# A change to a kernel

A Trainium2 kernel in raw Bass. Each change is traced through the code before it is run; then its result is given, and at the end why.

## The inputs

From the reference program:

~~~python
kernel_name = 'mk_decoder_postln_d1_seqx_r8_51a411'
~~~

The reference program's inputs, by name, type and shape:

~~~text
x: float32 [4, 256, 256]
ctx_512: float32 [4, 256, 64]
L0_attn_Wq: float32 [256, 256]
L0_attn_Wk: float32 [256, 64]
L0_attn_Wv: float32 [256, 64]
L0_attn_Wo: float32 [256, 256]
L0_xattn_W0: float32 [8, 64, 32]
L0_xattn_a_self0: float32 [8, 32]
L0_xattn_a_neigh0: float32 [8, 32]
L0_xattn_b0: float32 [8, 32]
L0_xattn_W1: float32 [8, 256, 32]
L0_xattn_a_self1: float32 [8, 32]
L0_xattn_a_neigh1: float32 [8, 32]
L0_xattn_b1: float32 [8, 32]
L0_ffn_gate_w: float32 [256, 8]
L0_ffn_gate_b: float32 [8]
L0_ffn_w1: float32 [8, 256, 1024]
L0_ffn_b1: float32 [8, 1024]
L0_ffn_w2: float32 [8, 1024, 256]
L0_ffn_b2: float32 [8, 256]
~~~

## The kernel

This version passes the check below. Parts that the changes do not touch are left out, as marked.

~~~python
from contextlib import ExitStack
import concourse.bass as bass
from concourse import mybir
F32 = mybir.dt.float32
BF16 = mybir.dt.bfloat16
F16 = mybir.dt.float16
U32 = mybir.dt.uint32
I32 = mybir.dt.int32
ALU = mybir.AluOpType
ACT = mybir.ActivationFunctionType
AX = mybir.AxisListType
P = 128
B, S, D = 4, 256, 256
N = B * S
# ... lines 15 to 17 left out
GH, GO, FIN = 8, 32, 64
# ... lines 19 to 31 left out
LAYERS = ((0, 0), (1, 0), (0, 1), (1, 1), (2, 0), (3, 0), (2, 1), (3, 1))
# ... lines 33 to 49 left out
def bc(ap, axis, n):
    a = ap.unsqueeze(axis)
    shape = list(a.shape)
    shape[axis] = n
    return a.to_broadcast(shape)
# ... lines 55 to 72 left out
def decoder_layer(nc, t, out):
    with ExitStack() as ctx:
        def sb(name, shape, dt=F32):
            return ctx.enter_context(nc.sbuf_tensor(name, shape, dt))
        def sem(name):
            return ctx.enter_context(nc.semaphore(name))
        ps = ctx.enter_context(nc.psum_tensor("ps", [P, 8, 512], F32))
        SB, EB, PB, OB, MB = (0, 1), (2, 3), (4, 5), 6, 7
        PROJ = (4, 2)
        w1 = sb("w1", [P, E, 2, F])
        w2 = sb("w2", [P, E, 8, D])
# ... lines 84 to 108 left out
        wq = carve([P, 2, 256])
        wk = carve([P, 2, 64])
# ... lines 111 to 116 left out
        qp = carve([P, B, 3, 2, S], BF16)
        kp = carve([32, B, 3, 2, S], BF16)
        carve = carver(w2[:, 2:E].rearrange("p e k f -> p (e k f)"))
        QS = carve([P, 2, 16, S], BF16)
# ... lines 121 to 167 left out
        before = sb("before", [P, P], BF16)
        ones_b = sb("ones_b", [P, P], BF16)
        KS = sb("KS", [P, 2, 2, 4, S], BF16)
# ... lines 171 to 197 left out
        x2T = KS[:, 0, :, :, :].rearrange("p a g n -> p (a g n)").bitcast(F32)[:, 0:2 * S].rearrange("p (a n) -> p a n", a=2)
        W1now = [KS[:, :, :, :, :].rearrange("p b a g n -> p (b a g n)").bitcast(F16), work[:, 6144:8192].bitcast(F16)]
# ... lines 200 to 222 left out
        tiles_e = sb("tiles_e", [P, E])
        base_e = sb("base_e", [P, E])
        end_e = sb("end_e", [P, E])
        tcl = sb("tcl", [P, TILES])
        te = sb("te", [P, TILES])
        tb = sb("tb", [P, TILES])
        trow = sb("trow", [P, TILES])
        last = sb("last", [P, 1])
        tab = sb("tab", [P, 2 * TILES + E], I32)
        padf = sb("padf", [P, E])
        zero = sb("zero", [P, ROW])
        selc = sb("selc", [16, E + 1])
        b1T = sb("b1T", [P, E * 8])
        qd = nc.dram_tensor("q_parts", (B, 2, 3, 8, 16, S), BF16, kind="Internal").ap()
        kd = nc.dram_tensor("k_parts", (B, 2, 3, 8, 4, S), BF16, kind="Internal").ap()
        xd = nc.dram_tensor("x_rows", (E * SLOT_ROWS, ROW), F32, kind="Internal").ap()
        yd = nc.dram_tensor("y_rows", (3 * N + P, D), F32, kind="Internal").ap()
        ld_x0 = sem("ld_x0")
        ld_const, ld_x, ld_w, ld_gat = (sem(n) for n in ("ld_const", "ld_x", "ld_w", "ld_gat"))
# ... lines 242 to 247 stand in the diff
        vw_ready = sem("vw_ready")
# ... lines 249 to 256 stand in the diff
        mt_full, mt_free = sem("mt_full"), sem("mt_free")
        feat_full, feat_in = sem("feat_full"), sem("feat_in")
        z_turned, z_read = sem("z_turned"), sem("z_read")
        t_full, t_free = sem("t_full"), sem("t_free")
        pv_done = sem("pv_done")
        o_full, o_free = sem("o_full"), sem("o_free")
        wo_ready, x1_ready = sem("wo_ready"), sem("x1_ready")
        var_ready, rstd_ready = sem("var_ready"), sem("rstd_ready")
        wa_ready = sem("wa_ready")
        pt_full, pt_copied = sem("pt_full"), sem("pt_copied")
        sn_full, sn_read, nT_full, nT_read = (sem(n) for n in ("sn_full", "sn_read", "nT_full", "nT_read"))
        nparts_ready = sem("nparts_ready")
        nb_full, nb_fifth, slope_done = sem("nb_full"), sem("nb_fifth"), sem("slope_done")
        masked = sem("masked")
        p_ready, recip_ready, p_scaled = (sem(n) for n in ("p_ready", "recip_ready", "p_scaled"))
        agg_done = sem("agg_done")
        zneg, zexp, z_drained = sem("zneg"), sem("zexp"), sem("z_drained")
        h_ready = sem("h_ready")
        x2_ready = sem("x2_ready")
# ... lines 276 to 305 left out
        def route_bank(b):
            return (OB, SB[0])[b % 2]
        def s_bank(b, k):
            return (EB if b == 1 else SB)[k % 2]
# ... lines 310 to 343 left out
        def _(sp):
            xT_rows = t["xT"].rearrange("(k p) n -> p k n", p=P)
            sp.dma_start(xT[:, :, 0:S], xT_rows[:, :, 0:S]).then_inc(ld_x0, 16)
            sp.dma_start(wq[:, :, :], t["wq"].rearrange("(k p) n -> p k n", p=P)).then_inc(ld_x0, 16)
            sp.dma_start(wk[:, :, :], t["wk"].rearrange("(k p) n -> p k n", p=P)).then_inc(ld_x0, 16)
            sp.dma_start(xT[:, :, S:N], xT_rows[:, :, S:N]).then_inc(ld_x, 16)
            sp.dma_start(wv[:, :, :], t["wv"].rearrange("(k p) n -> p k n", p=P)).then_inc(ld_x, 16)
            x_tok = t["x"].rearrange("(b t p) d -> b p t d", b=B, p=P)
            for b in range(2):
                sp.dma_start(x_sb[:, b], x_tok[b]).then_inc(x_in1[b], 16)
            sp.dma_start(wo[:, :, :], t["wo"].rearrange("(k p) n -> p k n", p=P)).then_inc(ld_w, 16)
            sp.dma_start(ctxT[:, :], t["ctxT"]).then_inc(ld_gat, 16)
            sp.dma_start(w0[:, :], t["w0"]).then_inc(ld_gat, 16)
            sp.dma_start(w1g[:, :, :], t["w1g"].rearrange("(k p) n -> p k n", p=P)).then_inc(ld_gat, 16)
            sp.dma_start(bT[:, :, :], t["bT"]).then_inc(ld_gat, 16)
            sp.dma_start(gw[:, :, :], t["gw"].rearrange("(k p) n -> p k n", p=P)).then_inc(rt_in, 16)
            sp.dma_start(gb[:, :], t["gb"].partition_broadcast(P)).then_inc(rt_in, 16)
            sp.dma_start(rowc[:, :], t["rowc"].partition_broadcast(P)).then_inc(rt_in, 16)
            sp.dma_start(selc[:, :], t["selc"]).then_inc(rt_in, 16)
            sp.dma_start(b1T[:, :], t["b1T"]).then_inc(rt_in, 16)
            for i in range(4):
                sp.dma_start(avec[:, i, :], t["avec"][i, :].partition_broadcast(P)).then_inc(ld_gat, 16)
            def parts(c):
                sp.wait_ge(rem_a, 4 * (c + 1))
                sp.wait_ge(part_a, 4 * (c + 1))
# ... lines 369 to 394 stand in the diff
                    for part in range(MAX_ROWS):
                        r = 64 * par + DATA_ROWS + part
                        q0 = 32 * par + 16 * part
                        sp.dma_start(QS[r:r + 1, b % 2, :, :], mT[q0:q0 + 16, b % 2, :]).then_inc(maxrows_in[b], 16)
            w1_rows = t["w1"].rearrange("e (k p) f -> e p k f", p=P)
            w2_rows = t["w2"].rearrange("e (k p) d -> e p k d", p=P)
            parts(0)
            sp.wait_ge(ones_ready, 2)
            sp.wait_ge(queries_clear, 1)
            stacks(0)
            parts(1)
            stacks(1)
            max_rows(0)
            parts(2)
            parts(3)
            def w1_load(e):
                wait(sp, w1_split, e - 1)
                sp.dma_start(w1raw[:, e % 2], w1_rows[e]).then_inc(w1_in[e % 2], 16)
            def x_load(b):
# ... lines 414 to 426 left out
            sp.wait_ge(x1_ready, B)
            for e in range(E - 2):
                sp.dma_start(w2raw(e), w2_rows[e]).then_inc(w2_in[e], 16)
            sp.wait_ge(x2_ready, B)
# ... lines 431 to 434 left out
            sp.wait_ge(scattered, 16 * 4 * B)
# ... lines 436 to 455 left out
            step(2, 0)
            with sp.Fori(1, 9) as i:
                step(2 * i + 1, 1)
                step(2 * i + 2, 0)
            step(19, 1)
            step(20, 0)
            load_w1(22, 0)
            sp.wait_ge(y_stored[0], 8 * (TILES + 1))
            sp.wait_ge(y_stored[1], 8 * (TILES - 1))
            sp.wait_ge(y_full, TILES)
            y_tok = yd[0:2 * N, :].rearrange("(k t p) d -> p k t d", k=2, p=P)
            for part in range(4):
                for k in range(2):
                    sp.dma_start(yg[:, 2 * part:2 * part + 2, k, :], y_tok[:, k, 2 * part:2 * part + 2, :]
                                 ).then_inc(gathered[part], 16)
            out_rows = out.rearrange("(t p) d -> p t d", p=P)
            for part in range(4):
                sp.wait_ge(out_ready, part + 1)
                sp.dma_start(out_rows[:, 2 * part:2 * part + 2, :], outs[:, 2 * part:2 * part + 2, :]).then_inc(stored, 16)
# ... lines 475 to 480 stand in the diff
                nc.gpsimd.memset(KS[64 * par + 32:64 * par + 64, :, par, :, :], 1.0).then_inc(ones_ready, 1)
            pool.wait_ge(ones_ready, 2)
            nc.gpsimd.memset(VW[:, :, :, :], 0.0).then_inc(ones_ready, 1)
            nc.gpsimd.memset(ones_w[:, :, :], 0.0).then_inc(ones_ready, 1)
            pool.wait_ge(ones_ready, 4)
            for c in range(4):
                nc.gpsimd.memset(ones_w[:, c, DK * c:DK * c + DK], 1.0).then_inc(vw_ready, 1)
            nc.gpsimd.memset(mhalf[:, :], -0.5).then_inc(pool_step, 1)
            pool.wait_ge(ld_const, 16 * 7)
            nc.gpsimd.tensor_copy(ident_b[:, :], ident[:, :]).then_inc(consts_ready, 1)
            nc.gpsimd.tensor_copy(maskS[:, :], cmask[:, 0, :]).then_inc(consts_ready, 1)
            nc.gpsimd.tensor_copy(maskT[:, :], cmask[:, 1, :]).then_inc(consts_ready, 1)
            nc.gpsimd.tensor_copy(before[:, :], umat[:, :]).then_inc(consts_ready, 1)
            nc.gpsimd.memset(delta[:, :, :].rearrange("p h n -> p (h n)").bitcast(U32), 0).then_inc(consts_ready, 1)
# ... lines 495 to 501 stand in the diff
            pool.wait_ge(ids_ready, 2)
            nc.gpsimd.tensor_copy(zero[:, D:D + 1], ids[:, T:T + 1]).then_inc(zero_ready, 1)
            nc.gpsimd.tensor_copy(x2e[:, :, D:D + 1], ids[:, 0:T].unsqueeze(2)).then_inc(ids_ready, 1)
            pool.wait_ge(ids_ready, 3)
            steps = [1]
            def inverse_root(k, n, at):
                at = slice(at, at + n)
                pool.wait_ge(var_ready, k + 1)
                nc.gpsimd.tensor_scalar(vare[:, at], mv[:, at, 1], EPS, None, ALU.add).then_inc(pool_step, 1)
                steps[0] += 1
                pool.wait_ge(pool_step, steps[0])
                nc.gpsimd.tensor_tensor(rstd[:, at], vare[:, at], mhalf[:, at], ALU.pow).then_inc(rstd_ready, 1)
            def windows(b):
                if b >= 2:
                    pool.wait_ge(pv_done, HKV * (b - 1))
                for c in range(4):
                    nc.gpsimd.tensor_copy(VW[:, b % 2, c::4, DK * c:DK * c + DK],
                                          V[:, 2 * b:2 * b + 2].rearrange("p t g d -> p (t g) d")[:, c::4, :]
                                          ).then_inc(vw_ready, 1)
# ... lines 521 to 552 left out
            pool.wait_ge(x2_ready, B)
            nc.gpsimd.memset(sel[:, :, :], 0.0).then_inc(sel_clear, 1)
            nc.gpsimd.memset(brow[:, :], 0.0).then_inc(sel_clear, 1)
            for b in range(2, B):
# ... lines 557 to 589 left out
            for part in range(4):
                inverse_root(2 * B + part, 2, 2 * part)
        @block.scalar
        def _(act):
# ... lines 594 to 600 left out
            def split(c):
                for part in range(2):
                    for kind, dst in enumerate((qp[:, c], kp[:, c])):
                        if part == 0:
# ... lines 605 to 607 left out
                        nc.scalar.activation(dst[:, part], rot[0:(P, 32)[kind], kind], ACT.Copy).then_inc(part_a, 1)
# ... lines 609 to 615 left out
            def exps(b, g, units=range(SLOTS)):
                for u in units:
# ... lines 618 to 621 left out
                    nc.scalar.activation(PT[:, g % 2, u, :], ps[:, SB[k % 2], :], ACT.Exp,
                                         scale=SCALE).then_inc(t_free, 1)
            def copy_maxima(b):
                act.wait_ge(mt_full, b + 1)
                nc.scalar.activation(mT[:, b % 2, :], ps[0:64, pb_bank("mt", b), 0:S // 2].bitcast(BF16), ACT.Copy).then_inc(mt_free, 1)
            def fifth(j):
                act.wait_ge(nb_full, j + 1)
                nc.scalar.activation(nfifth[:, j % 2].rearrange("p a j -> p (a j)"), ps[:, EB[j % 2], :], ACT.Copy,
                                     scale=0.2).then_inc(nb_fifth, 1)
            def gexp(n):
                act.wait_ge(masked, n + 1)
                for i in range(2):
                    ins = nc.scalar.activation(es[:, n % RING, i, :], es[:, n % RING, i, :], ACT.Exp, scale=-1.0,
                                               bias=mx[:, n % RING, i:i + 1],
                                               accum_out=psums[:, n % RING, i:i + 1])
                ins.then_inc(p_ready, 1)
            def pt_copy(n):
                act.wait_ge(pt_full, n + 1)
                if n >= 6:
                    act.wait_ge(agg_done, (n // 2 - 3) // 2 + 1)
                nc.scalar.activation(PTg[:, n // 2 % 3, :, :, n % 2, :], ps[:, pb_bank("p", n), :].rearrange(
                    "p (h j i) -> p h j i", h=2, j=2), ACT.Copy).then_inc(pt_copied, 1)
# ... lines 644 to 653 stand in the diff
                act.wait_ge(w2_in[e], 16)
                act.wait_ge(w1_split, E)
                if 2 <= e < E:
                    act.wait_ge(w2_low, e - 1)
                    act.wait_ge(w2_high, e - 1)
                nc.scalar.activation(W2[:, e, :, 0, :], w2raw(e), ACT.Copy, scale=UP).then_inc(w2_high, 1)
            def steps():
                for k in range(STEPS):
                    li, r = divmod(k, 8)
                    slots = at_step(T_STEP, k)
                    if 1 <= k <= UNITS:
                        gexp(k - 1)
                    if r in (1, 3, 5) and k + 1 < UNITS:
                        fifth((k + 1) // 2)
                    for b, g, u in slots[:2]:
                        exps(b, g, [u])
                    if 0 <= k - 3 < UNITS:
                        pt_copy(k - 3)
                    for b, g, u in slots[2:]:
# ... lines 673 to 721 left out
            copy_x2(B - 1)
            route_exp(B - 1)
# ... lines 724 to 731 left out
            def gelu_tile(n, par):
                e = act.value_load(tab[0:1, bass.ds(n, 1)], min_val=0, max_val=E - 1)
                for half in range(2):
                    cols = slice(512 * half, 512 * half + 512)
                    act.wait_ge(h_full, 2 * n + half + 1)
                    wait(act, gl_done, 2 * n + half - 1)
                    for f in range(4 * half, 4 * half + 4):
                        ins = nc.scalar.activation(hid[:, P * f:P * f + P], ps[:, 2 + 2 * par + half, P * (f % 4):P * (f % 4) + P],
                                                   ACT.Gelu_apprx_tanh, bias=b1T[:, bass.ds(e * 8 + f, 1)], scale=1.0 / UP)
                    ins.then_inc(g_done, 1)
                    act.wait_ge(g_done, 2 * n + half + 1)
                    wait(act, y_full, n - 1)
                    nc.scalar.activation(gp[:, par, 0, 4 * half:4 * half + 4, :].rearrange("p k n -> p (k n)"), hid[:, cols],
# ... lines 745 to 752 left out
        def _(dve):
# ... lines 754 to 758 left out
            nc.vector.memset(QS[:, :, :, :].rearrange("p b h n -> p (b h n)").bitcast(U32), 0).then_inc(queries_clear, 1)
            dve.wait_ge(ld_const, 16 * 7)
            def rotate(c):
                kinds = ((P, ropeq, qp[:, c]), (32, ropek, kp[:, c]))
                dve.wait_ge(proj_ready, c + 1)
                for kind, (rows, table, dst) in enumerate(kinds):
                    src = ps[0:rows, PROJ[c % 2] + kind, :].rearrange("p (e n) -> p e n", e=2)
                    c_, s_, r_ = rc[0:rows, kind], rs[0:rows, kind], rot[0:rows, kind]
                    link(nc.vector.tensor_tensor(c_, src, bc(table[0:rows, 0, :], 1, 2), ALU.mult))
                    link(nc.vector.tensor_tensor(s_, src, bc(table[0:rows, 1, :], 1, 2), ALU.mult))
                    nc.vector.tensor_tensor(r_[:, 0], c_[:, 0], s_[:, 1], ALU.subtract)
                    nc.vector.tensor_tensor(r_[:, 1], s_[:, 0], c_[:, 1], ALU.add).then_inc(rot_done, 1)
                for part in range(2):
                    for kind, (rows, table, dst) in enumerate(kinds):
                        r_ = rot[0:rows, kind]
                        dve.wait_ge(part_a, 4 * c + 2 * part + kind + 1)
                        nc.vector.tensor_tensor(r_ if part == 0 else dst[:, 2], r_, dst[:, part], ALU.subtract
                                                ).then_inc(rem_a, 1)
                        if part == 0:
                            dve.wait_ge(rem_a, 4 * c + kind + 1)
            rotate(0)
            rotate(1)
            rotate(2)
            def fold(nth):
                L, k, i = (0, 0, nth) if nth < 2 else (1, nth // 2 - 1, nth % 2)
                rows = FIN if L == 0 else P
                w = w0[:, :] if L == 0 else w1g[:, k, :]
                o = wa0[:, 8 * i:8 * i + 8] if L == 0 else wa1[:, k, 8 * i:8 * i + 8]
                if nth:
                    dve.wait_ge(wa_ready, nth)
                link(nc.vector.tensor_tensor(watmp[0:rows, :], w, avec[0:rows, 2 * L + i, :], ALU.mult))
                nc.vector.tensor_reduce(o, watmp[0:rows, :].rearrange("p (h o) -> p h o", h=GH), AX.X, ALU.add
                                        ).then_inc(wa_ready, 1)
            def low_w1(e):
                dve.wait_ge(w1_high, e + 1)
                nc.vector.scalar_tensor_tensor(out=W1[:, e, :, 1, :], in0=w1raw[:, e % 2], scalar=UP, in1=W1[:, e, :, 0, :],
                                               op0=ALU.mult, op1=ALU.subtract).then_inc(w1_split, 1)
            def low_w2(e):
                dve.wait_ge(w2_high, e + 1)
# ... lines 798 to 804 stand in the diff
                    if u == 0:
                        o, w = mneg[:, 0, par, 4 * gg:4 * gg + 4], 4
                    else:
                        o, w = mneg[:, 1, par, 4 * gg + 2 * u - 2:4 * gg + 2 * u], 2
                    nc.vector.tensor_reduce(o, ps[:, s_bank(b, k), :].rearrange("p (h j) -> p h j", h=w), AX.X,
                                            ALU.max, negate=True).then_inc(s_free, 1)
            def maxima_parts(b):
                dve.wait_ge(s_free, (b + 1) * HKV * SLOTS)
                if b >= 1:
                    dve.wait_ge(mt_full, b)
                link(nc.vector.tensor_copy(mb[:, :, :, 0, :], mneg[:, :, :, :]))
                nc.vector.tensor_tensor(mb[:, :, :, 1, :], mneg[:, :, :, :], mb[:, :, :, 0, :], ALU.subtract
                                        ).then_inc(mparts, 1)
            def normalise(b, half):
                dve.wait_ge(pv_done, HKV * b + 4 * half + 4)
                link(nc.vector.reciprocal(orv[:, :], ps[:, OB, S:2 * S]))
                nc.vector.tensor_tensor(attnT[:, half, :], ps[:, OB, 0:S], orv[:, :], ALU.mult).then_inc(o_free, 1)
            def norm_in(src, at, n=2):
                for i in range(n):
# ... lines 824 to 845 left out
            def graph_out(b):
                dve.wait_ge(z_turned, b + 1)
                rows = x2[:, 2 * b:2 * b + 2, :]
                z = ps[:, pb_bank("z", LAYERS.index((b, 1))), :].rearrange("p (a d) -> p a d", a=2)
                nc.vector.tensor_tensor(rows, z, x1[:, b % 3], ALU.add).then_inc(z_read, 1)
                dve.wait_ge(z_read, b + 1)
                norm_in(rows, 2)
            def graph_norm(b):
                rows = x2[:, 2 * b:2 * b + 2, :]
                norm_out(norm_x2(b), rows, rows, 2).then_inc(x2_ready, 1)
                dve.wait_ge(x2_ready, b + 1)
            def sn_parts(li):
                dve.wait_ge(sn_full, li + 1)
                sn = ps[:, pb_bank("sn", li), 0:32].rearrange("p (t s h) -> p t s h", t=2, s=2)
                wait(dve, masked, 8 * (li - 1))
                wait(dve, nT_full, li)
                nc.vector.tensor_scalar(sself[:, li % 2], sn[:, :, 0, :], -0.8, None, ALU.mult)
                link(nc.vector.tensor_copy(nparts[:, :, 0, :], sn[:, :, 1, :]))
                nc.vector.tensor_tensor(nrest[:, :, :], sn[:, :, 1, :], nparts[:, :, 0, :], ALU.subtract).then_inc(sn_read, 1)
                dve.wait_ge(sn_read, li + 1)
                link(nc.vector.tensor_copy(nparts[:, :, 1, :], nrest[:, :, :]))
                nc.vector.tensor_tensor(nparts[:, :, 2, :], nrest[:, :, :], nparts[:, :, 1, :], ALU.subtract
                                        ).then_inc(nparts_ready, 1)
            def n_turned(li):
# ... lines 870 to 876 stand in the diff
                b = LAYERS[li][0]
                dve.wait_ge(nb_fifth, n // 2 + 1)
                wait(dve, pt_full, n - RING + 1)
                for i in range(2):
                    ins = nc.vector.scalar_tensor_tensor(
                        out=es[:, n % RING, i, :], in0=ps[:, EB[n // 2 % 2], S * i:S * i + S],
                        scalar=sself[:, li % 2, it, 2 * hp + i:2 * hp + i + 1], in1=nfifth[:, n // 2 % 2, i, :],
                        op0=ALU.add, op1=ALU.min)
                ins.then_inc(slope_done, 1)
                dve.wait_ge(slope_done, n + 1)
                for i in range(2):
                    ins = nc.vector.tensor_tensor_reduce(
                        out=es[:, n % RING, i, :], in0=es[:, n % RING, i, :], in1=Mt[:, b % 2, it, :], scale=1.0,
                        scalar=3.0e38, op0=ALU.add, op1=ALU.min, accum_out=mx[:, n % RING, i:i + 1])
                ins.then_inc(masked, 1)
            def elu_out(li, g):
                b, L = LAYERS[li]
                dve.wait_ge(zexp, 2 * li + g + 1)
                if L == 0 and b >= 1:
# ... lines 896 to 900 left out
            def steps():
                for k in range(STEPS):
# ... lines 903 to 924 left out
                    for b, half in at_step(NORM_STEP, k):
                        normalise(b, half)
# ... lines 927 to 941 left out
            def route_logits(b):
                dve.wait_ge(logit_ready, b + 1)
                nc.vector.tensor_tensor(lg[:, :, :], ps[:, route_bank(b), 0:2 * E].rearrange("p (t e) -> p t e", t=2),
                                        bc(gb[:, :], 1, 2), ALU.add).then_inc(logits_read, 1)
                dve.wait_ge(logits_read, b + 1)
                link(nc.vector.tensor_reduce(lmax[:, :], lg[:, :, :], AX.X, ALU.max))
                link(nc.vector.tensor_tensor(lg[:, :, :], lg[:, :, :], bc(lmax[:, :], 2, E), ALU.subtract))
                nc.vector.tensor_copy(lmax[:, :], lmax[:, :]).then_inc(lexp_in, 1)
            def route_choose(b):
# ... lines 951 to 953 left out
                link(nc.vector.tensor_tensor(prob[:, :, :], prob[:, :, :], bc(lsum[:, :], 2, E), ALU.mult))
# ... lines 955 to 961 left out
                link(nc.vector.scalar_tensor_tensor(out=wk2[:, 2 * b:2 * b + 2, :], in0=top[:, :, 0:2], scalar=1.0 / UP,
                                                    in1=bc(wsum[:, :], 2, 2), op0=ALU.mult, op1=ALU.mult))
                for i in range(2):
                    link(nc.vector.tensor_tensor(oh[:, 2 * b + i], bc(iota_e, 1, 2), bc(topf[:, i, :], 2, E), ALU.is_equal))
                nc.vector.tensor_tensor(chosen[:, :, :], oh[:, 2 * b:2 * b + 2, 0, :], oh[:, 2 * b:2 * b + 2, 1, :], ALU.add).then_inc(chosen_ready, 1)
            def route_slots(b):
                dve.wait_ge(rank_ready, b + 1)
                link(nc.vector.tensor_tensor(pos[:, :, :], ps[:, route_bank(b), 0:2 * E].rearrange("p (t e) -> p t e", t=2),
                                             bc(run[:, :], 1, 2), ALU.add))
                nc.vector.tensor_tensor(run[:, :], run[:, :], ps[:, route_bank(b), 2 * E:3 * E], ALU.add).then_inc(ranks_read, 1)
                link(nc.vector.tensor_tensor(pos[:, :, :], pos[:, :, :], bc(stride_e, 1, 2), ALU.add))
                for i in range(2):
                    link(nc.vector.tensor_tensor(ohp[:, i], oh[:, 2 * b + i], bc(pos[:, i, :], 1, 2), ALU.mult))
# ... lines 975 to 978 left out
            def tables():
                link(nc.vector.tensor_tensor(big[:, 0:E, :], bc(run[:, :], 2, E), bc(tile_j, 1, E), ALU.is_gt))
                link(nc.vector.tensor_reduce(tiles_e[:, :], big[:, 0:E, :], AX.X, ALU.add))
                link(nc.vector.tensor_tensor(big[:, 0:E, :], lower, bc(tiles_e[:, :], 1, E), ALU.mult))
# ... lines 983 to 986 left out
                link(nc.vector.tensor_tensor(big[:, :, :], bc(tcl[:, :], 2, E), bc(end_e[:, :], 1, TILES), ALU.is_ge))
                link(nc.vector.tensor_reduce(te[:, :], big[:, :, :], AX.X, ALU.add))
                link(nc.vector.tensor_tensor(big2[:, :, :], big[:, :, :], bc(tiles_e[:, :], 1, TILES), ALU.mult))
# ... lines 990 to 1020 left out
            route_choose(B - 2)
            route_logits(B - 1)
            route_slots(B - 2)
            route_choose(B - 1)
            route_slots(B - 1)
# ... lines 1026 to 1047 left out
            def low_half(n, par, half):
                g = gp[:, par, :, 4 * half:4 * half + 4, :].rearrange("p s k n -> p s (k n)")
                dve.wait_ge(gh_done, 2 * n + half + 1)
                nc.vector.tensor_tensor(g[:, 1, :], hid[:, 512 * half:512 * half + 512], g[:, 0, :], ALU.subtract
# ... lines 1052 to 1079 left out
            def combine(part):
                dve.wait_ge(gathered[part], 16 * 2)
                for k in range(2):
                    for i in range(2 * part, 2 * part + 2):
                        ins = nc.vector.scalar_tensor_tensor(out=x2[:, i, :], in0=yg[:, i, k, :], scalar=wk2[:, i, k:k + 1],
                                                             in1=x2[:, i, :], op0=ALU.mult, op1=ALU.add)
                    link(ins)
                norm_in(x2[:, 2 * part:2 * part + 2, :], 2 * part)
            def final_norm(part):
                tiles = slice(2 * part, 2 * part + 2)
                norm_out(2 * B + part, outs[:, tiles, :], x2[:, tiles, :], 2 * part).then_inc(out_ready, 1)
            for part in range(5):
                if part < 4:
                    combine(part)
                if part >= 1:
                    final_norm(part - 1)
        @block.tensor
        def _(pe):
            def project(c):
                tok = slice(S * c, S * c + S)
                wait(pe, rot_done, 2 * (c - 1))
                for kind, (w, rows) in enumerate(((wq, P), (wk, 32))):
                    for e in range(2):
                        for k in range(2):
                            ins = nc.tensor.matmul(ps[0:rows, PROJ[c % 2] + kind, S * e:S * e + S],
# ... lines 1105 to 1110 stand in the diff
            project(1)
            for tt in range(T):
                for k in range(2):
                    ins = nc.tensor.matmul(ps[:, MB, 64 * tt:64 * tt + 64], xT[:, k, 128 * tt:128 * tt + 128],
                                           wv[:, k, :], start=(k == 0), stop=(k == 1))
# ... lines 1116 to 1127 stand in the diff
                        wait(pe, t_free, b * HKV * SLOTS)
                for u in units:
                    k = (b * HKV + g) * SLOTS + u
                    if k >= 2:
                        pe.wait_ge(s_free, k - 1)
                    bank = ps[:, s_bank(b, k), :]
                    if u == 0:
                        nc.tensor.matmul(bank.rearrange("p (h j) -> p h j", h=4), maskS[:, :], bc(ident_b[:, :], 1, 4),
# ... lines 1136 to 1151 stand in the diff
                pe.wait_ge(mparts, b + 1)
                if b == 0:
                    pe.wait_ge(rot_done, 6)
                pb_wait(pe, "mt", b)
                dst = ps[0:64, pb_bank("mt", b), 0:S // 2].bitcast(BF16)
                for qt in range(2):
                    ins = nc.tensor.transpose(dst[:, 128 * qt:128 * qt + 128],
# ... lines 1159 to 1165 stand in the diff
                for u in units:
                    k = (b * HKV + g) * SLOTS + u
                    if k >= 2:
                        pe.wait_ge(t_free, k - 1)
                    bank = ps[:, SB[k % 2], :]
                    if u < 2:
                        nc.tensor.matmul(bank.rearrange("p (h j) -> p h j", h=2)[:, :, 0:128], maskT[:, :],
                                         bc(ident_b[:, :], 1, 2), start=True, stop=False, skip_group_check=True)
                        ins = nc.tensor.matmul(bank.rearrange("p (h j) -> p h j", h=2),
                                               KS[:, b % 2, par, gg, 0:128],
                                               QS[:, b % 2, 4 * gg + 2 * u:4 * gg + 2 * u + 2, :],
                                               start=False, stop=True, skip_group_check=True)
                    else:
                        nc.tensor.matmul(bank.rearrange("p (h j) -> p h j", h=4), maskT[:, :],
                                         bc(ident_b[:, :], 1, 4), start=True, stop=False, skip_group_check=True)
                        ins = nc.tensor.matmul(bank.rearrange("p (h j) -> p h j", h=4),
                                               KS[:, b % 2, par, gg, 128:256],
                                               QS[:, b % 2, 4 * gg:4 * gg + 4, 128:256],
                                               start=False, stop=True, skip_group_check=True)
                    ins.then_inc(t_full, 1)
            def values(b, g):
# ... lines 1187 to 1193 left out
                for kt in range(2):
                    for part, w in enumerate((VW[:, b % 2, kt * HKV + g, :], ones_w[:, c, :])):
                        for i in range(4):
                            pt = PT[:, g % 2, i // 2, S * (i % 2):S * (i % 2) + S] if kt == 0 else \
                                PT[:, g % 2, 2, P * i:P * i + P]
                            ins = nc.tensor.matmul(ps[32 * i:32 * i + 32, OB, S * part + P * kt:S * part + S], w, pt,
                                                   start=(c == 0 and kt == 0 and part == 0), stop=(c == 3 and kt == 1 and part == 1),
# ... lines 1201 to 1220 left out
            def self_neigh(li):
                kt, src, _, wa = layer_in(*LAYERS[li])
# ... lines 1223 to 1230 left out
            def features(li):
                kt, src, w, _ = layer_in(*LAYERS[li])
# ... lines 1233 to 1285 left out
            def steps():
                for k in range(STEPS):
# ... lines 1288 to 1295 left out
                    for units, (b, g, u) in slots[:2]:
                        units(b, g, [u])
                    for b, g in at_step(V_STEP, k):
                        values(b, g)
                    for units, (b, g, u) in slots[2:]:
                        units(b, g, [u])
# ... lines 1302 to 1316 left out
                    for b, half in at_step(NORM_STEP, k):
                        if half == 1:
# ... lines 1319 to 1328 left out
            def turn_x2(b):
                pe.wait_ge(x2_ready, b + 1)
                pe.wait_ge(x1_ready, B)
                wait(pe, ranks_read, b - 1)
                turn(ps[:, route_bank(b), :], x2[:, 2 * b:2 * b + 2, :]).then_inc(x2_turned, 1)
            def logits(b):
                pe.wait_ge(x2T_ready, b + 1)
                for i in range(2):
                    for k in range(2):
                        ins = nc.tensor.matmul(ps[:, route_bank(b), E * i:E * i + E], x2T[:, k, 128 * i:128 * i + 128], gw[:, k, :],
                                               start=(k == 0), stop=(k == 1))
                ins.then_inc(logit_ready, 1)
            def ranks(b):
                pe.wait_ge(chosen_ready, b + 1)
                pe.wait_ge(logits_read, b + 1)
                nc.tensor.matmul(ps[:, route_bank(b), 0:E], before[:, :], chosen[:, 0, :], start=True, stop=True)
                nc.tensor.matmul(ps[:, route_bank(b), E:2 * E], before[:, :], chosen[:, 1, :], start=True, stop=False)
                nc.tensor.matmul(ps[:, route_bank(b), E:2 * E], ones_b[:, :], chosen[:, 0, :], start=False, stop=True)
                nc.tensor.matmul(ps[:, route_bank(b), 2 * E:3 * E], ones_b[:, :], chosen[:, 0, :], start=True, stop=False)
                nc.tensor.matmul(ps[:, route_bank(b), 2 * E:3 * E], ones_b[:, :], chosen[:, 1, :], start=False, stop=True
                                 ).then_inc(rank_ready, 1)
# ... lines 1350 to 1355 stand in the diff
                if g >= 1:
                    values(0, g - 1)
                if g == 4:
                    pe.wait_ge(rt_in, 80)
                    pe.wait_ge(ld_gat, 16 * 8)
                    pe.wait_ge(wa_ready, 6)
                    self_neigh(0)
                    features(0)
                if g >= 3:
                    scores(1, g - 3)
                if g == 7:
                    turn_n(0)
            for g in range(6, HKV):
                scores(1, g)
            attn_proj(0)
            turn_maxima(1)
            spread_n(0)
            for g in range(2):
                scores_t(1, g)
            steps()
            turn_x2(B - 1)
            logits(B - 1)
            ranks(B - 2)
            ranks(B - 1)
# ... lines 1380 to 1389 left out
            def mm1(n, par):
# ... lines 1391 to 1393 left out
                for half in range(2):
                    wait(pe, g_done, 2 * n + half - 3)
                    for f in range(4):
                        for k in range(2):
                            for xs, ws in ((0, 0), (1, 0), (0, 1)):
                                c0 = 512 * half + P * f
                                ins = nc.tensor.matmul(ps[:, 2 + 2 * par + half, P * f:P * f + P], w[:, k, ws, c0:c0 + P],
# ... lines 1401 to 1420 left out
                mm1(n, par)
                mm2(n - 1, 1 - par, e_before)
            pe.wait_ge(w1_split, E)
            pe.wait_ge(w2_low, E)
            pe.wait_ge(brow_ready, 1)
            turn_x(0, 0)
            turn_x(1, 1)
            mm1(0, 0)
            step(1, 1)
            step(2, 0)
            tiles_of(pe, step)
            step(21, 1)
            mm1(22, 0)
            mm2(21, 1, expert(21))
            mm2(22, 0, expert(22))
def kernel(**inputs):
    import numpy as np
    import concourse.bacc as bacc
    from concourse import mybir as mb_
# ... lines 1440 to 1447 stand in the diff
    rope = np.stack([np.cos(ang), np.sin(ang)], 1).astype(f32)
    r = np.arange(P)
# ... lines 1450 to 1457 stand in the diff
        "w1g": i["xattn_W1"].transpose(1, 0, 2).reshape(D, D),
        "avec": np.stack([i["xattn_" + n].reshape(D) for n in ("a_self0", "a_neigh0", "a_self1", "a_neigh1")]),
        "bT": np.stack([i["xattn_" + n].reshape(2, P) for n in ("b0", "b1")]).transpose(2, 0, 1),
        "ident": np.eye(P, dtype=f32),
        "ids": np.concatenate([np.arange(N).reshape(T, P), 2 * N + np.arange(P)[None]]).T.astype(f32),
        "cmask": np.stack([above, above.T], 1),
        "ropeq": np.tile(np.repeat(rope, 16, 0), (2, 1, 1)),
        "ropek": np.tile(np.repeat(rope, 4, 0), (2, 1, 1)),
        "umat": (r[:, None] < r[None, :]).astype(f32),
        "gw": i["ffn_gate_w"], "gb": i["ffn_gate_b"],
        "rowc": np.concatenate([np.arange(E), np.arange(E) * SLOT_ROWS, np.arange(E) * P,
                                (np.arange(E)[None, :] < np.arange(E)[:, None]).reshape(-1), np.arange(24)]).astype(f32),
        "b1T": i["ffn_b1"].reshape(E, 8, P).transpose(2, 0, 1).reshape(P, E * 8),
        "b2": np.tile(i["ffn_b2"], (2, 1)),
        "selc": np.concatenate([np.tile(np.eye(E), (2, 1)), np.repeat([[0.0], [-1.0]], E, 0)], 1).astype(f32),
        "w1": i["ffn_w1"], "w2": i["ffn_w2"],
        "delta": -np.tile(np.eye(GH, dtype=f32), (3, 1)),
        "zeros": np.zeros((MAX_ROWS, 16 * S // 2), f32),
    }
# ... lines 1477 to 1484 left out
    return got.results[0]["out_0_dram"].reshape(B, S, D)
~~~

## The check

Each version is built for the chip and then run in the instruction-level simulator with its race detector on. The run must end, and the outputs must be finite and agree with the reference within bounds. A version can fail by a data race, a semaphore race, a deadlock, NaN or inf, wrong values, a read of memory that it has not written, or a refusal by the build. The simulator fills memory that was never written with NaN and refuses most reads of bytes that still belong to an earlier tile.

## Change 1, to the kernel above

~~~diff
--- before.py
+++ after.py
@@ -242,6 +242,7 @@
         consts_ready = sem("consts_ready")
         rows_clear, queries_clear = sem("rows_clear"), sem("queries_clear")
         ones_ready = sem("ones_ready")
+        ones_set = sem("ones_set")
         proj_ready = sem("proj_ready")
         v_ready = sem("v_ready")
         v_done = sem("v_done")
@@ -249,8 +250,8 @@
         rot_done = sem("rot_done")
         part_a = sem("part_a")
         rem_a = sem("rem_a")
-        parts_out = [sem(f"parts_out{c}") for c in range(B)]
-        stacks_in = [sem(f"stacks_in{b}") for b in range(B)]
+        parts_out = [[sem(f"parts_out{c}{par}") for par in range(2)] for c in range(B)]
+        stacks_in = [[sem(f"stacks_in{b}{par}") for par in range(2)] for b in range(B)]
         maxrows_in = [sem(f"maxrows_in{b}") for b in range(B)]
         s_full, s_free = sem("s_full"), sem("s_free")
         mparts = sem("mparts")
@@ -369,26 +370,25 @@
                 for par in range(2):
                     sp.dma_start(qd[c, par].rearrange("a (e p) h n -> (p h) (a e) n", e=2),
                                  qp[64 * par:64 * par + 64, c].rearrange("p a e n -> p (a e) n")
-                                 ).then_inc(parts_out[c], 16)
+                                 ).then_inc(parts_out[c][par], 16)
                     sp.dma_start(kd[c, par].rearrange("a (e p) h n -> (p h) (a e) n", e=2),
                                  kp[16 * par:16 * par + 16, c].rearrange("p a e n -> p (a e) n")
-                                 ).then_inc(parts_out[c], 16)
+                                 ).then_inc(parts_out[c][par], 16)
             def stacks(b):
-                sp.wait_ge(parts_out[b], 4 * 16)
                 if b >= 2:
                     sp.wait_ge(t_full, HKV * SLOTS * (b - 1))
-                for part, (j, n) in enumerate(((0, 3), (3, 2), (5, 1))):
-                    for par in range(2):
+                for par in range(2):
+                    sp.wait_ge(parts_out[b][par], 2 * 16)
+                    for part, (j, n) in enumerate(((0, 3), (3, 2), (5, 1))):
                         rows = slice(64 * par + 8 * j, 64 * par + 8 * (j + n))
                         sp.dma_start(QS[rows, b % 2, :, :].rearrange("p h n -> p (h n)"),
-                                     bc(qd[b, par, part].rearrange("p h n -> p (h n)"), 0, n)).then_inc(stacks_in[b], 16)
+                                     bc(qd[b, par, part].rearrange("p h n -> p (h n)"), 0, n)).then_inc(stacks_in[b][par], 16)
                         sp.dma_start(KS[rows, b % 2, par, :, :], kd[b, par, 0:n].rearrange("a p h n -> (a p) h n")
-                                     ).then_inc(stacks_in[b], 16)
-                if b >= 2:
-                    for par in range(2):
+                                     ).then_inc(stacks_in[b][par], 16)
+                    if b >= 2:
                         r = 64 * par + DATA_ROWS
                         sp.dma_start(QS[r:r + MAX_ROWS, b % 2, :, :].rearrange("p h n -> p (h n)").bitcast(F32), t["zeros"]
-                                     ).then_inc(stacks_in[b], 16)
+                                     ).then_inc(stacks_in[b][par], 16)
             def max_rows(b):
                 sp.wait_ge(mt_free, b + 1)
                 for par in range(2):
@@ -475,6 +475,7 @@
             sp.wait_ge(stored, 64)
         @block.gpsimd
         def _(pool):
+            nc.gpsimd.memset(ones_b[:, :], 1.0).then_inc(ones_set, 1)
             nc.gpsimd.memset(KS[:, :, :, :, :].rearrange("p b a g n -> p (b a g n)").bitcast(U32), 0).then_inc(rows_clear, 1)
             pool.wait_ge(rows_clear, 1)
             for par in range(2):
@@ -495,7 +496,6 @@
             nc.gpsimd.memset(nT[:, :, :].rearrange("p l n -> p (l n)").bitcast(U32), 0).then_inc(consts_ready, 1)
             pool.wait_ge(consts_ready, 6)
             nc.gpsimd.tensor_copy(delta[0:24, :, :], bc(delta8[:, :], 2, P)).then_inc(consts_ready, 1)
-            nc.gpsimd.memset(ones_b[:, :], 1.0).then_inc(consts_ready, 1)
             nc.gpsimd.memset(run[:, :], 0.0).then_inc(consts_ready, 1)
             nc.gpsimd.memset(mone[:, :], -1.0).then_inc(ids_ready, 1)
             nc.gpsimd.memset(zero[:, :], 0.0).then_inc(ids_ready, 1)
@@ -644,10 +644,11 @@
             def high_w1(e):
                 if e == 0:
                     for c in range(B):
-                        act.wait_ge(parts_out[c], 4 * 16)
+                        for par in range(2):
+                            act.wait_ge(parts_out[c][par], 2 * 16)
                     act.wait_ge(v_ready, 1)
                     act.wait_ge(wa_ready, 6)
-                    act.wait_ge(consts_ready, 9)
+                    act.wait_ge(consts_ready, 8)
                 act.wait_ge(w1_in[e % 2], 16 * (e // 2 + 1))
                 nc.scalar.activation(W1[:, e, :, 0, :], w1raw[:, e % 2], ACT.Copy, scale=UP).then_inc(w1_high, 1)
             def high_w2(e):
@@ -798,7 +799,7 @@
                 nc.vector.scalar_tensor_tensor(out=W2[:, e, :, 1, :], in0=w2raw(e), scalar=UP, in1=W2[:, e, :, 0, :],
                                                op0=ALU.mult, op1=ALU.subtract).then_inc(w2_low, 1)
             def maxima(b, g, units=range(SLOTS)):
-                par, gg = g % 2, g // 2
+                par, gg = g // 4, g % 4
                 for u in units:
                     k = (b * HKV + g) * SLOTS + u
                     dve.wait_ge(s_full, k + 1)
@@ -870,7 +871,7 @@
                 dve.wait_ge(nT_full, li + 1)
                 wait(dve, nb_full, 4 * (li - 1))
                 if li == 0:
-                    dve.wait_ge(consts_ready, 9)
+                    dve.wait_ge(consts_ready, 8)
                 nc.vector.tensor_copy(nT[0:24, li % 2], ps[0:24, pb_bank("nT", li), 0:S // 2].bitcast(BF16)).then_inc(nT_read, 1)
             def mask_max(n):
                 li, hp, it = unit(n)
@@ -1105,6 +1106,12 @@
                                                    w[:, k, rows * e:rows * e + rows], xT[:, k, tok],
                                                    start=(k == 0), stop=(k == 1))
                 ins.then_inc(proj_ready, 1)
+            def keep_warm(n):
+                for _ in range(n):
+                    nc.tensor.matmul(ps[:, SB[0], :].rearrange("p (h j) -> p h j", h=4), ones_b[:, :], bc(ones_b[:, :], 1, 4),
+                                     start=True, stop=True)
+            pe.wait_ge(ones_set, 1)
+            keep_warm(10)
             pe.wait_ge(ld_x0, 48)
             project(0)
             pe.wait_ge(ld_x, 32)
@@ -1116,12 +1123,15 @@
             ins.then_inc(v_ready, 1)
             project(2)
             project(3)
-            pe.wait_ge(consts_ready, 9)
+            pe.wait_ge(consts_ready, 8)
             pe.wait_ge(v_done, 1)
             def scores(b, g, units=range(SLOTS)):
-                par, gg = g % 2, g // 2
+                par, gg = g // 4, g % 4
+                rows = slice(0, 64 if b == 0 and par == 0 else P)
+                if gg == 0 and 0 in units:
+                    for half in range(2) if b > 0 and par == 0 else (par,):
+                        pe.wait_ge(stacks_in[b][half], 16 * (6 if b < 2 else 7))
                 if g == 0 and 0 in units:
-                    pe.wait_ge(stacks_in[b], 16 * (12 if b < 2 else 14))
                     if b == 1:
                         pe.wait_ge(rot_done, 2 * B)
                     else:
@@ -1136,16 +1146,16 @@
                                          start=True, stop=False, skip_group_check=True)
                         for i in range(4):
                             ins = nc.tensor.matmul(bank[:, 128 * i:128 * i + 128],
-                                                   QS[:, b % 2, 4 * gg + i, 0:128],
-                                                   KS[:, b % 2, par, gg, 0:128],
+                                                   QS[rows, b % 2, 4 * gg + i, 0:128],
+                                                   KS[rows, b % 2, par, gg, 0:128],
                                                    start=False, stop=True, skip_group_check=True)
                     else:
                         nc.tensor.matmul(bank.rearrange("p (h j) -> p h j", h=2)[:, :, 128:256], maskS[:, :],
                                          bc(ident_b[:, :], 1, 2), start=True, stop=False, skip_group_check=True)
                         for i in range(2):
                             ins = nc.tensor.matmul(bank[:, 256 * i:256 * i + 256],
-                                                   QS[:, b % 2, 4 * gg + 2 * u - 2 + i, 128:256],
-                                                   KS[:, b % 2, par, gg, 0:256],
+                                                   QS[rows, b % 2, 4 * gg + 2 * u - 2 + i, 128:256],
+                                                   KS[rows, b % 2, par, gg, 0:256],
                                                    start=False, stop=True, skip_group_check=True)
                     ins.then_inc(s_full, 1)
             def turn_maxima(b):
@@ -1159,7 +1169,7 @@
                                               mb[:, qt].rearrange("p a b h -> p (a b h)"), ident_b[:, :])
                 ins.then_inc(mt_full, 1)
             def scores_t(b, g, units=range(SLOTS)):
-                par, gg = g % 2, g // 2
+                par, gg = g // 4, g % 4
                 if g == 0 and 0 in units:
                     pe.wait_ge(maxrows_in[b], 16 * 4)
                     pe.wait_ge(s_free, (b + 1) * HKV * SLOTS)
@@ -1350,6 +1360,7 @@
             for g in range(HKV):
                 scores(0, g)
             turn_maxima(0)
+            keep_warm(8)
             for g in range(HKV + 1):
                 if g < HKV:
                     scores_t(0, g)
@@ -1440,8 +1451,8 @@
     from concourse.bass_utils import run_bass_kernel_spmd as run
     f32 = np.float32
     i = {k.replace("L0_", ""): np.asarray(v) for k, v in inputs.items()}
-    wq = i["attn_Wq"].reshape(D, 4, 2, 4, 4, 2)
-    wk = i["attn_Wk"].reshape(D, 4, 2, 4, 2)
+    wq = i["attn_Wq"].reshape(D, 2, 4, 4, 4, 2)
+    wk = i["attn_Wk"].reshape(D, 2, 4, 4, 2)
     s = np.arange(S, dtype=f32)
     theta = (f32(1.0) / f32(10000.0) ** (f32(2.0) * np.arange(DK // 2, dtype=f32) / f32(DK))).astype(f32)
     ang = (s[None, :] * theta[:, None]).astype(f32)
@@ -1450,8 +1461,8 @@
     above = np.where(r[:, None] > r[None, :], f32(-3.0e38), f32(0.0)).astype(f32)
     arrays = {
         "xT": i["x"].reshape(N, D).T, "x": i["x"].reshape(N, D), "ctxT": i["ctx_512"].reshape(N, FIN).T,
-        "wq": wq.transpose(0, 5, 2, 4, 1, 3).reshape(D, 256),
-        "wk": wk.transpose(0, 4, 2, 3, 1).reshape(D, 64),
+        "wq": wq.transpose(0, 5, 1, 4, 2, 3).reshape(D, 256),
+        "wk": wk.transpose(0, 4, 1, 3, 2).reshape(D, 64),
         "wv": i["attn_Wv"],
         "wo": i["attn_Wo"].reshape(2, 4, 4, DK, D).transpose(0, 2, 1, 3, 4).reshape(D, D),
         "w0": i["xattn_W0"].transpose(1, 0, 2).reshape(FIN, D),
~~~

### Trace

1. The diff, in order.
   - New semaphore `ones_set`.
   - `parts_out` and `stacks_in` become lists indexed by batch and `par`.
   - `parts(c)` increments `parts_out[c][par]`. `stacks(b)` loops over `par` outside, waits per `par`, and increments `stacks_in[b][par]`.
   - Pool: the `ones_b` memset moves to the front on `ones_set`, leaving `consts_ready`.
   - Scalar: `high_w1` waits on both halves, and on `consts_ready` 8.
   - Vector: `maxima` takes `par, gg = g // 4, g % 4`; `n_turned` waits for 8.
   - Tensor: `keep_warm` writes bank `SB[0]` = 0, 10 times at the start and 8 times after `turn_maxima(0)`. `scores` and `scores_t` remap `g`; `scores` slices `rows` and waits per half.
   - Host: `wq` and `wk` reshape and transpose differently.

2. Counts of the split semaphores. `parts(c)` issues one `qd` and one `kd` DMA per `par`: 32 on each `parts_out[c][par]`, and the waits are `2 * 16` = 32. `stacks(b)` issues 3 parts x 2 DMAs per `par` = 96 for b < 2, plus the zeros DMA = 112 for b >= 2. The waits are 16 * 6 = 96 and 16 * 7 = 112. Each wait needs the complete total, so no partial mix of two DMAs can meet it, which is the danger the Trainium skill's DMA page names for shared semaphores. The counts agree.

3. DRAM order. The par 0 stack DMAs read only `qd[b, 0]` and `kd[b, 0]`, written by the two DMAs behind `parts_out[b][0]`. The par 1 reads come after `parts_out[b][1]`. For b >= 2 the wait `t_full >= 24 * (b - 1)` still precedes both, so slot `b % 2` has lost its old readers. The queue issues `parts(0)` before `stacks(0)` and `parts(1)` before `stacks(1)`; no cycle arises.

4. Count of `consts_ready`. Four `tensor_copy` (`ident_b`, `maskS`, `maskT`, `before`) give 4, the `delta` memset 5, the `nT` memset 6, the copy into `delta[0:24]` 7, the `run` memset 8. Pool's own wait for 6 precedes the delta copy and never counted `ones_b`. The three printed waits for the full value are now 8, the exact total. Any wait in the left-out lines cannot be seen.

5. Who orders `ones_b` for its readers? `ones_b` has its own `sb(...)` allocation. Pool writes it first of all, and `pe.wait_ge(ones_set, 1)` precedes `keep_warm(10)`. The later reader `ranks` is on the same engine after that wait. The next Pool instruction is a memset of `KS`, another tensor, also from partition 0; here the two need no order.

6. Operands of `keep_warm`. Stationary is `ones_b` [128, 128] bf16; moving is `bc(ones_b[:, :], 1, 4)` = [128, 4, 128], 512 columns; output is bank 0 as [128, 4, 128] fp32, exactly 2 KiB. The shape matches the passing mask matmul. The output is finite (128) and has no reader.

7. First `keep_warm(10)`: does anybody touch bank 0? `project` uses `PROJ[c % 2] + kind` = 4, 5, 2, 3; the V projection uses `MB` = 7. The next bank 0 use is `scores(0, 0)` unit k = 0, on the tensor engine, with `start=True`. The Trainium skill's TensorE page states that matmuls start and end in program order, so DVE, waiting on `s_full >= 1`, reads after both.

8. Second `keep_warm(8)`: could DVE still be reducing bank 0? For b = 0, bank 0 holds even k, last k = 22, and DVE reads it under `s_free`. `turn_maxima(0)` begins with `pe.wait_ge(mparts, 1)`. `maxima_parts(0)` waits `s_free >= 24` before its copies, and only its last instruction increments `mparts`. So all 24 reductions are finished before the tensor engine continues.

9. Could the scalar engine be reading bank 0 in `copy_maxima(0)`? That bank is `pb_bank("mt", 0)`, whose body is left out. `turn_maxima` waits `rot_done >= 6` for b = 0, meaning rotation of c = 2, which used banks 4 and 5; that wait fits a bank of `PB` = (4, 5) and would be pointless for bank 0. The first `exps` of bank 0 follows `t_full`, which `scores_t(0, 0)` raises after the warm matmuls. The printed lines show no overlap.

10. The new mapping of heads. Old `wq` axes are (gg, par, i, p, e), with kv = 2*gg + par. New axes are (par, gg, i, p, e), with kv = 4*par + gg. The transpose (0, 5, 1, 4, 2, 3) yields (D, e, par, p, gg, i), the same order the old one yielded. `wk` with (0, 4, 1, 3, 2) gives (D, e, par, p, gg), again the same. For g = 5: par 1, gg 1, kv = 5. `scores`, `maxima` and `scores_t` all use `g // 4, g % 4`.

11. Do values and outputs follow? `windows` fills `VW` by natural g, with `c::4`; `wo` reshapes as (2, 4, 4, DK, D), half then c. Step g was kv g before and still is. `mneg[:, ., par, 4 * gg ...]` uses head slot 4*gg + i, and `max_rows` places 16 rows per `par` and `part` into the 16 head slots of `QS`; the layouts remain matched.

12. The rows slice. For b = 0 and g = 0..3, `rows` = 0:64. `KS` at `par` 0 is nonzero only in rows 0:64: the whole tensor is cleared, ones go to 64*par + 32 onward at that `par`, and the DMAs write `64 * par + 8 * j`. Omitting rows 64:128 drops products with zero. Meanwhile par 1 DMAs write `QS` rows 64:112 and `KS[..., par=1]`, disjoint from the reads. At g = 4 `rows` = 0:128 and `pe.wait_ge(stacks_in[0][1], 96)` covers the upper half.

13. Other batches. For b = 1, g = 0 the loop is `range(2)`, so both halves are waited for before 128-row reads; g = 4 waits half 1 again. b = 2 and 3 do the same at 112. Max rows 48:64 come from the `queries_clear` memset, or the zeros DMA; SP waits `queries_clear` and `ones_ready >= 2` before `stacks(0)`, so the tensor engine's DMA wait carries those writes too.

14. Legality of 64 rows. Both operands start at partition 0 with K = 64, an aligned position in the array. The mask matmul (K = 128) precedes it in the same bank; both cover row groups 0 and 1. The skill's PSUM collision warning concerns different row tiles of one tiling mode; here the smaller tile shares rows with the full one, and the accumulated output covers all 128 output partitions either way. The mask's bits are set on its own columns; unmasked columns of units u > 0 have clear bits and are overwritten as before.

15. `high_w1(0)` waits for both halves of all four `parts_out`, the same set of DMAs as before. There are nine extra semaphores; the total cannot be formed.

16. Weighing. No printed line yields a fault. The riskiest new access is the second `keep_warm` on bank 0, closed by `pe.wait_ge(mparts, b + 1)` behind `dve.wait_ge(s_free, ...)`. Next is the early 64-row read, closed by the zero rows and the per-half wait. Residual doubt lies in left-out users of the changed counts. The forecast is a pass.

Verdict before the run: it passes the check (chance of passing: 90 in 100).

### Result

The version passed the check. It also gave the right result on a Trainium2 chip.

## Why change 1 passed

A near version failed with a data race:

~~~text
RaceCondition: Single-core race (core 0)
READ(w2) without proper synchronization with prior op WRITE(w2) that updates stacks_in01 to 16, but this READ only waited on stacks_in01 >= 0. The prior op is SDMA packets on HWDGE queue of SP (qSPDynamicHW) engines 0,1,2 (#31 on engine 0).
Prior Instruction I-89 :  SP DMACopy wait:S[parts_out01]>=32 out=[dt.bfloat16@w2_set+2105344:[[32768, 24], [1, 1], [1, 4096]]] in=[dt.bfloat16@q_parts_set+98304:[[0, 3], [4096, 8], [1, 4096]]] queue=qSPDynamicHW mode=Copy oob_is_err=True cce_op=AluOpType.bypass single_packet=False ant_dge_precooked=False  update:S[stacks_in01]+=16
[cut]
~~~

From that version to this one:

~~~diff
--- before.py
+++ after.py
@@ -1128,6 +1128,8 @@
             def scores(b, g, units=range(SLOTS)):
                 par, gg = g // 4, g % 4
+                rows = slice(0, 64 if b == 0 and par == 0 else P)
                 if gg == 0 and 0 in units:
-                    pe.wait_ge(stacks_in[b][par], 16 * (6 if b < 2 else 7))
+                    for half in range(2) if b > 0 and par == 0 else (par,):
+                        pe.wait_ge(stacks_in[b][half], 16 * (6 if b < 2 else 7))
                 if g == 0 and 0 in units:
                     if b == 1:
@@ -1145,6 +1147,6 @@
                         for i in range(4):
                             ins = nc.tensor.matmul(bank[:, 128 * i:128 * i + 128],
-                                                   QS[:, b % 2, 4 * gg + i, 0:128],
-                                                   KS[:, b % 2, par, gg, 0:128],
+                                                   QS[rows, b % 2, 4 * gg + i, 0:128],
+                                                   KS[rows, b % 2, par, gg, 0:128],
                                                    start=False, stop=True, skip_group_check=True)
                     else:
@@ -1153,6 +1155,6 @@
                         for i in range(2):
                             ins = nc.tensor.matmul(bank[:, 256 * i:256 * i + 256],
-                                                   QS[:, b % 2, 4 * gg + 2 * u - 2 + i, 128:256],
-                                                   KS[:, b % 2, par, gg, 0:256],
+                                                   QS[rows, b % 2, 4 * gg + 2 * u - 2 + i, 128:256],
+                                                   KS[rows, b % 2, par, gg, 0:256],
                                                    start=False, stop=True, skip_group_check=True)
                     ins.then_inc(s_full, 1)
~~~

The easiest place to break is splitting the stack wait by half. `scores(0, g)` for `g` 0 to 3 has `par` 0 and waits only for `stacks_in[0][0]` at 96, while SP may still be writing the other half's rows. The line that keeps this right is `rows = slice(0, 64 if b == 0 and par == 0 else P)`, used on both `QS` and `KS`. It loses nothing, since `KS` at `par` 0 is zero in rows 64 to 127. For `b > 0`, where all 128 rows are read, the loop `for half in range(2) if b > 0 and par == 0 else (par,)` waits for both halves.

The near version waited for `stacks_in[b][par]` alone and read `QS[:, ...]`. In its message, I-89 is the write behind `parts_out01` and `stacks_in01`. Its offset 2105344 is 64 rows of 32768 plus 8192, so it writes 24 partitions from 64, the first `par` 1 block of `QS`. The read "only waited on stacks_in01 >= 0". The reader's id is cut; it is likely the first `scores(0, 0)` matmul on `QS`.

The rule comes from the message and code: a read must be ordered after every earlier DMA writing bytes it covers, here by a wait on that DMA's semaphore, even where the other operand is zero. The printed message does not show the similar 128-row read for `b` 1 and up, which in the near version waited for one half only.

The trace in hindsight. The forecast was right. Step 12 decided it, with step 13 for the later batches: the 64-row slice keeps the early reads off rows 64 to 111, which the other half's DMAs write. The near version's message confirms that this was the live risk. Step 16 ranked it second, behind the second `keep_warm`; no run shown here failed on `keep_warm`.

Step 13 says "Max rows 48:64". `maxrows_in` at `16 * 4` over two halves gives two max rows per half, so they are rows 48 and 49; the rest of `QS` up to 63 stays zero from the first memset. The conclusion stands.

Step 9 rested on the left-out body of `pb_bank`, and step 4 on unseen waits; the pass settles both in the simulator. Step 14's argument that a 64-row matmul may follow a 128-row one in a bank agrees with the right result on the chip.

To carry over. When one DMA completion wait is split by partition half, check that every matmul issued after only one half's wait reads only that half's partitions, in both operands, even where the other half would be multiplied by zero.
